# A change to a kernel

A Trainium2 kernel in raw Bass. Each change is traced through the code before it is run; then its result is given, and at the end why.

## The inputs

The reference program's inputs, by name, type and shape:

~~~text
L0_attn_x: float32 [4, 1024, 512]
L0_attn_wq: float32 [512, 512]
L0_attn_wk: float32 [512, 128]
L0_attn_wv: float32 [512, 128]
L0_attn_wo: float32 [512, 512]
L0_attn_gq: float32 [1, 4, 128]
L0_attn_gk: float32 [1, 128]
L0_ffn_gate_w: float32 [32, 512]
L0_ffn_bias: float32 [32]
L0_ffn_w_gate: float32 [32, 256, 512]
L0_ffn_w_up: float32 [32, 256, 512]
L0_ffn_w_down: float32 [32, 512, 256]
L0_ffn_sg: float32 [256, 512]
L0_ffn_su: float32 [256, 512]
L0_ffn_sd: float32 [512, 256]
~~~

## The kernel

This version passes the check below. Parts that the changes do not touch are left out, as marked.

~~~python
from contextlib import ExitStack
import numpy as np
import concourse.bass as bass
from concourse import mybir
F32 = mybir.dt.float32
F32R = mybir.dt.float32r
BF16 = mybir.dt.bfloat16
I32 = mybir.dt.int32
U32 = mybir.dt.uint32
ALU = mybir.AluOpType
ACT = mybir.ActivationFunctionType
AX = mybir.AxisListType
P = 128
B, SEQ, D = 4, 1024, 512
TOK = B * SEQ
NT = TOK // P
KB = D // P
E, TOPK, FF = 32, 6, 256
FB = FF // P
CAP = 192
HALF = CAP // 2
ROUTE_SCALE = 1.5
H, DH = 4, 128
# ... lines 24 to 34 stand in the diff
RING = 9
WGU, WDN = KB * 2 * FF, FB * D
WALL = WGU + WDN
NO_SLOT = 4000.0
SWIGLU_LIMIT = 10.0
LN_EPS, RMS_EPS = 1e-5, 1e-6
def split_products(pe, out, hi_lo_weights, hi_lo_moving, first, last):
    wh, wl = hi_lo_weights
    mh, ml = hi_lo_moving
    pe.matmul(out, wh, mh, start=first, stop=False)
    pe.matmul(out, wh, ml, start=False, stop=False)
    return pe.matmul(out, wl, mh, start=False, stop=last)
# ... lines 47 to 51 left out
def allocate_kept(nc, ctx):
    k = Kept()
    k.ffn_semaphores = []
    def sb(name, shape, dt):
        return ctx.enter_context(nc.sbuf_tensor(name, shape, dt))
# ... lines 57 to 63 left out
    k.shared_hi = sb("shared_hi", [P, WALL], F32R)
    k.shared_lo = sb("shared_lo", [P, WALL], F32R)
    k.router = sb("router", [P, KB, 3, E], F32R)
# ... lines 67 to 71 left out
def setup(nc, a, k, htab, accs):
    with ExitStack() as ctx:
        sb = lambda name, shape, dt: ctx.enter_context(nc.sbuf_tensor(name, shape, dt))
        sem = lambda name: ctx.enter_context(nc.semaphore(name))
# ... lines 76 to 81 left out
        zeros = sb("zeros", [HALF, ROW], F32)
        no_weights = sb("no_weights", [P, KB, E], F32)
        loaded, zeroed, dumps = sem("setup_loaded"), sem("setup_zeroed"), sem("setup_dumps")
        hi_ready = sem("setup_hi")
        with nc.Block() as block:
# ... lines 87 to 100 left out
            def _(pool):
                pool.memset(k.ones_bf[:, :], 1.0)
                pool.memset(no_weights[:, :, :], 0.0)
                pool.memset(k.ln_eps[:, :], LN_EPS)
                pool.memset(k.rms_eps[:, :], RMS_EPS)
                pool.memset(zeros[:, :], 0.0).then_inc(zeroed, 1)
            @block.scalar
            def _(act):
# ... lines 109 to 117 left out
                act.activation(k.wo_hi[:, :, :], raw_wo[:, :, :], ACT.Copy).then_inc(hi_ready, 1)
            @block.vector
            def _(dve):
                dve.wait_ge(hi_ready, 1)
                for lo, raw, hi in ((k.router[:, :, 1, :], raw_router[:, :, :], k.router[:, :, 0, :]),
                                    (k.shared_lo[:, :], raw_shared[:, :], k.shared_hi[:, :]),
# ... lines 124 to 130 stand in the diff
        sem = lambda name: own_semaphore(nc, k, f"{name}{n}")
        x = [sb(f"d_x{u}_", [P, GT, D], F32) for u in range(2)]
        h = [sb(f"d_h{u}_", [P, GT, D], F32) for u in range(2)]
        y = [sb(f"d_y{u}_", [P, GT, D], F32) for u in range(2)]
        stats = sb("d_stats", [P, GT, 6], F32)
# ... lines 136 to 143 stand in the diff
        in_lo = [sb(f"d_in_lo{u}_", [P, FB, GTOK], F32R) for u in range(2)]
        ps_t = [pb(f"d_ps_t{i}_") for i in range(2)]
        ps_gate = [pb(f"d_ps_gate{b}_") for b in range(FB)]
        ps_up = [pb(f"d_ps_up{b}_") for b in range(FB)]
        ps_down = [pb(f"d_ps_down{i}_") for i in range(2)]
        lg_t = sb("d_lg_t", [3 * E, GTOK], F32)
        x_loaded = [[sem(f"d_x_loaded{u}{m}_") for m in range(2)] for u in range(2)]
        h_stored = [sem(f"d_h_stored{u}_") for u in range(2)]
        y_stored = [sem(f"d_y_stored{u}_") for u in range(2)]
        stats_ready, std_ready, h_ready = sem("d_stats_ready"), sem("d_std_ready"), sem("d_h_ready")
        t_ready, t_hi, t_lo = sem("d_t_ready"), sem("d_t_hi"), sem("d_t_lo")
        lg_ready, lg_out, lg_turned, lg_taken = sem("d_lg_ready"), sem("d_lg_out"), sem("d_lg_turned"), sem("d_lg_taken")
        gu_ready, silu_ready, mul_ready = sem("d_gu_ready"), sem("d_silu_ready"), sem("d_mul_ready")
        ihi_ready, ilo_ready = sem("d_ihi_ready"), sem("d_ilo_ready")
        d_ready, y_done = sem("d_d_ready"), sem("d_y_done")
        gu_hi = k.shared_hi[:, 0:WGU].rearrange("p (k c) -> p k c", k=KB)
        gu_lo = k.shared_lo[:, 0:WGU].rearrange("p (k c) -> p k c", k=KB)
# ... lines 161 to 167 stand in the diff
            def _(sp):
                def load(g, u, m):
                    sp.dma_start(x[u][:, 2 * m:2 * m + 2, :], half(src, g, m)).then_inc(x_loaded[u][m], 16)
                for u in range(2):
                    sp.sem_inc(h_stored[u], 16)
                    sp.sem_inc(y_stored[u], 16)
                    for m in range(2):
# ... lines 175 to 198 stand in the diff
                    act.wait_ge(stats_ready, g + 1)
                    act.activation(std[u][:, :], mv[u][:, :, 1], ACT.Sqrt, bias=k.ln_eps[:, :]).then_inc(std_ready, 1)
                def turn(g, u):
                    for c in range(KB):
                        act.wait_ge(t_ready, 4 * g + c + 1)
                        act.activation(ht_hi[u][:, c, :], ps_t[c % 2][:, :], ACT.Copy).then_inc(t_hi, 1)
                    act.wait_ge(lg_ready, g + 1)
                    act.activation(lg_t[:, :], ps_t[0][0:3 * E, :], ACT.Copy).then_inc(lg_out, 1)
                def inner(g, u, b):
                    act.wait_ge(gu_ready, 2 * g + b + 1)
# ... lines 209 to 229 stand in the diff
                dve.sem_inc(mul_ready, 2)
                dve.sem_inc(y_done, 2)
                def take_stats(i, u):
                    for m in range(2):
                        dve.wait_ge(x_loaded[u][m], 16 * i + 16)
# ... lines 235 to 249 left out
                def turn(g, u):
                    for c in range(KB):
                        dve.wait_ge(t_hi, 4 * g + c + 1)
                        dve.tensor_tensor(ht_lo[u][:, c, :], ps_t[c % 2][:, :], ht_hi[u][:, c, :].bitcast(F32),
                                          ALU.subtract).then_inc(t_lo, 1)
                def take_logits(g):
                    dve.wait_ge(lg_turned, g + 1)
                    dve.tensor_scalar(logits[:, bass.ds(g * GT, GT), :],
                                      ps_t[1][:, 0:GT * 3 * E].rearrange("p (j c) -> p j c", j=GT)[:, :, 0:2 * E],
                                      1.0, None, ALU.mult).then_inc(lg_taken, 1)
                def inner(g, u, b):
                    dve.wait_ge(silu_ready, 2 * g + b + 1)
                    dve.tensor_tensor(inter[b][:, :], silu[b][:, :], ps_up[b][:, :], ALU.mult)
                    dve.drain()
                    dve.tensor_scalar(inter[b][:, :], inter[b][:, :], SWIGLU_LIMIT, -SWIGLU_LIMIT,
                                      ALU.min, ALU.max).then_inc(mul_ready, 1)
# ... lines 266 to 278 stand in the diff
                    def add_residual(j):
                        dve.wait_ge(d_ready, 4 * g + j + 1)
# ... lines 281 to 301 stand in the diff
                    pe.wait_ge(t_lo, 4 * g + c + 1)
                    for j in range(GT):
                        got = pe.transpose(ps_t[c % 2][:, j * P:(j + 1) * P], h[u][:, j, c * P:(c + 1) * P],
                                           k.ident[:, :])
                    got.then_inc(t_ready, 1)
                def router(g, u):
                    pe.wait_ge(t_lo, 4 * g + 4 + 2)
# ... lines 309 to 320 left out
                def gate_up(g, u, b):
                    pe.wait_ge(mul_ready, 2 * g + b + 1)
# ... lines 323 to 326 left out
                    got.then_inc(gu_ready, 1)
                def down(g, u, j, b):
                    pe.wait_ge(ilo_ready, 2 * g + b + 1)
                    if b == 0:
                        pe.wait_ge(y_done, 4 * g + j + 1)
                    tok = slice(j * P, (j + 1) * P)
                    got = split_products(pe, ps_down[j % 2][:, :], (in_hi[u][:, b, tok], in_lo[u][:, b, tok]),
# ... lines 334 to 370 stand in the diff
        sem = lambda name: own_semaphore(nc, k, f"{name}{n}")
# ... lines 372 to 406 stand in the diff
        counted, code_done = sem("r_counted"), sem("r_code_d")
        hots, ida, tabbed, tab_done = sem("r_hots"), sem("r_ida"), sem("r_tabbed"), sem("r_tab")
        turned = sem("r_turned")
        flat = lambda t: t[:, :, :].rearrange("p t e -> p (t e)")
        per_token = lambda ap: ap.rearrange("p (t o) -> p t o", o=1).to_broadcast(wide)
# ... lines 412 to 429 stand in the diff
                act.activation(t2[:, :, :], t1[:, :, :], ACT.Abs)
                act.drain()
# ... lines 432 to 476 stand in the diff
                dve.drain()
# ... lines 478 to 491 stand in the diff
                    dve.tensor_copy(by_expert(t2)[:, :, i * NT // 2:(i + 1) * NT // 2],
# ... lines 493 to 498 stand in the diff
                for i in range(2):
                    dve.tensor_tensor(t5[:, i * NT // 2:(i + 1) * NT // 2, :],
                                      ps_cum[i][:, :].rearrange("p (t e) -> p t e", e=E),
                                      by_expert(t4)[:, :, i * NT // 2:(i + 1) * NT // 2].rearrange("p e t -> p t e"),
                                      ALU.add)
                dve.drain()
# ... lines 505 to 538 stand in the diff
                dve.tensor_copy(idx[:, :], ps_cum[0][0:HALF, 0:2 * E])
# ... lines 540 to 548 stand in the diff
                    pe.matmul(ps_cum[i][:, :], k.upto_bf[:, :], cols, start=True, stop=True)
# ... lines 550 to 560 stand in the diff
                with pe.Fori(1, NT // 2 - 1) as i:
                    body(i, 0)
# ... lines 563 to 569 stand in the diff
        sb = lambda name, shape, dt: ctx.enter_context(nc.sbuf_tensor(f"{name}{n}", shape, dt))
        pb = lambda name: ctx.enter_context(nc.psum_tensor(f"{name}{n}", [P, 512], F32))
        sem = lambda name: own_semaphore(nc, k, f"{name}{n}")
        raw = [sb(f"e_raw{u}_", [P, WALL], F32) for u in range(2)]
        w_hi = [sb(f"e_w_hi{u}_", [P, WALL], F32R) for u in range(2)]
# ... lines 575 to 581 left out
        silu = sb("e_silu", [HALF, 2, FF], F32)
        inter = sb("e_inter", [HALF, 2, FF], F32)
        in_hi = sb("e_in_hi", [P, FB * CAP], F32R)
        in_lo = sb("e_in_lo", [P, FB * CAP], F32R)
        y = [[sb(f"e_y{u}{q}_", [HALF, D], F32) for q in range(2)] for u in range(2)]
        ps_t = [pb(f"e_ps_t{i}_") for i in range(2)]
        ps_gu = [pb(f"e_ps_gu{q}_") for q in range(2)]
        ps_in = pb("e_ps_in")
        ps_down = [pb(f"e_ps_down{q}_") for q in range(2)]
# ... lines 591 to 594 left out
        t_ready, t_hi, t_lo, col_done = sem("e_t_ready"), sem("e_t_hi"), sem("e_t_lo"), sem("e_col_done")
        gu_ready, silu_ready, mul_ready = sem("e_gu_ready"), sem("e_silu_ready"), sem("e_mul_ready")
        in_turned, ihi_ready, ilo_ready = sem("e_in_turned"), sem("e_ihi_ready"), sem("e_ilo_ready")
        d_ready, y_ready = sem("e_d_ready"), sem("e_y_ready")
# ... lines 599 to 815 left out
def attention(nc, a, k, src, dst):
    softmax_scale = DH ** -0.5
    HK = H + 1
    half = DH // 2
    with ExitStack() as ctx:
        sb = lambda name, shape, dt: ctx.enter_context(nc.sbuf_tensor(name, shape, dt))
        sem = lambda name: ctx.enter_context(nc.semaphore(name))
# ... lines 823 to 849 left out
        wide = [ctx.enter_context(nc.psum_tensor(f"a_wide{i}", [P, SEQ], F32)) for i in range(2)]
        bank = [ctx.enter_context(nc.psum_tensor(f"a_bank{i}", [P, 512], F32)) for i in range(4)]
        ps_t = [wide[0][:, 0:512], wide[0][:, 512:1024]]
# ... lines 853 to 856 left out
        loaded, seen = sem("a_loaded"), sem("a_seen_by_gpsimd")
        x_loaded = [sem(f"a_x_loaded{u}") for u in range(2)]
        stats_ready, std_ready, h_ready = sem("a_stats"), sem("a_std_ready"), sem("a_h_ready")
        t_ready, t_hi, t_lo = sem("a_t_ready"), sem("a_t_hi"), sem("a_t_lo")
# ... lines 861 to 867 left out
        out_ready, y_done = sem("a_out_ready"), sem("a_y_done")
        r_loaded = [sem(f"a_r_loaded{u}") for u in range(2)]
        y_stored = [sem(f"a_y_stored{u}") for u in range(2)]
# ... lines 871 to 899 left out
                def store(b, s):
                    row = sp.snap(b * SEQ + s * P)
                    sp.wait_ge(y_done, tiles0(b) + s + 1 + 1)
                    sp.dma_start(dst[bass.ds(row, P), :], res[s % 2][:, :]).then_inc(y_stored[s % 2], 16)
# ... lines 904 to 929 left out
                def root(b, j):
                    act.wait_ge(stats_ready, tiles0(b) + j + 1)
                    act.activation(std[j % 2][:, :], mv[j % 2][:, 1:2], ACT.Sqrt, bias=k.ln_eps[:, :]).then_inc(std_ready, 1)
                def turn(b, j):
                    act.wait_ge(t_ready, tiles0(b) + j + 1)
                    act.activation(ht[0][j % 2][:, :, :].rearrange("p k t -> p (k t)"), ps_t[j % 2],
                                   ACT.Copy).then_inc(t_hi, 1)
# ... lines 937 to 1015 left out
                def take_stats(b, j):
                    dve.wait_ge(x_loaded[j % 2], b * 16 * (NQ // 2) + 16 * (j // 2) + 16)
                    dve.bn_stats(stats[j % 2][:, :], x[j % 2][:, :])
# ... lines 1019 to 1023 left out
                def normalise(j):
                    dve.tensor_scalar(h[j % 2][:, :], x[j % 2][:, :], mv[j % 2][:, 0:1], rstd[j % 2][:, :],
                                      ALU.subtract, ALU.mult).then_inc(h_ready, 1)
                def turn(b, j):
                    dve.wait_ge(t_hi, tiles0(b) + j + 1)
                    dve.tensor_tensor(ht[1][j % 2][:, :, :].rearrange("p k t -> p (k t)"), ps_t[j % 2],
                                      ht[0][j % 2][:, :, :].rearrange("p k t -> p (k t)").bitcast(F32),
                                      ALU.subtract).then_inc(t_lo, 1)
# ... lines 1032 to 1092 left out
                def add_residual(b, s):
                    u = s % 2
                    dve.wait_ge(r_loaded[u], b * 16 * (NQ // 2) + 16 * (s // 2) + 16)
                    dve.wait_ge(out_ready, tiles0(b) + s + 1)
                    dve.tensor_tensor(res[u][:, :], ps_y, res[u][:, :], ALU.add).then_inc(y_done, 1)
# ... lines 1098 to 1187 left out
                def turn(b, j):
                    pe.wait_ge(h_ready, tiles0(b) + j + 1)
                    for c in range(KB):
                        got = pe.transpose(ps_t[j % 2][:, c * P:(c + 1) * P], h[j % 2][:, c * P:(c + 1) * P], k.ident[:, :])
                    got.then_inc(t_ready, 1)
# ... lines 1193 to 1292 left out
def build_program(nc, a, out):
    with ExitStack() as ctx:
        k = allocate_kept(nc, ctx)
        htab = nc.dram_tensor("htab", [ROWS, ROW], F32).ap()
        x1 = nc.dram_tensor("x_after_ffn", [ROWS, D], F32).ap()
        x2 = nc.dram_tensor("x_after_attention", [TOK, D], F32).ap()
        slot_dram = nc.dram_tensor("slot_table", [E * CAP], F32).ap()
# ... lines 1300 to 1308 stand in the diff
        ffn(1, x2, out)
def constants():
    tok = np.arange(TOK).reshape(NT, P)
# ... lines 1312 to 1320 stand in the diff
    turn = lambda t: np.ascontiguousarray(t.astype(np.float32).reshape(NQ, P, DH // 2).transpose(1, 0, 2))
    return {
        "ident": np.eye(P, dtype=np.float32),
# ... lines 1324 to 1333 stand in the diff
    }
def laid_out(x, wq, wk, wv, wo, gq, gk, gate_w, bias, w_gate, w_up, w_down, sg, su, sd):
    rows = lambda w, blocks: w.reshape(blocks, P, -1).transpose(1, 0, 2)
    whole = lambda g, u, d: np.concatenate(
        [rows(np.concatenate([g.T, u.T], 1), KB).reshape(P, WGU), rows(d.T, FB).reshape(P, WDN)], 1)
# ... lines 1339 to 1363 left out
    got = run_bass_kernel_spmd(nc, [arrays], core_ids=[0])
    return got.results[0]["out"][0:TOK].reshape(B, SEQ, D)
~~~

## The check

Each version is built for the chip and then run in the instruction-level simulator with its race detector on. The run must end, and the outputs must be finite and agree with the reference within bounds. A version can fail by a data race, a semaphore race, a deadlock, NaN or inf, wrong values, a read of memory that it has not written, or a refusal by the build. The simulator fills memory that was never written with NaN and refuses most reads of bytes that still belong to an earlier tile. The race detector takes semaphore waits and drains, with what follows from them, as order. Queue order serves between TensorE's matmuls and transposes, except in the row-tile case below; on another engine it does not order a compute instruction's write after an earlier compute instruction's read, whatever the distance. It also counts as data races, when nothing orders them, two engines on one PSUM bank and 32-partition quadrant, reads included; two matmuls from different row tiles of one tiling mode into one bank and quadrant; and two Pool instructions in which different Q7 cores both read or both write the same 16 partitions, the cores being counted from each operand's start partition. A wait on an engine's compute instruction covers its earlier compute instructions. Most reads of SBUF or PSUM bytes last written under another tensor's name are refused, padding included.

## Change 1, to the kernel above

~~~diff
--- before.py
+++ after.py
@@ -24,11 +24,14 @@
 GT = 4
 G = NT // GT
 GTOK = GT * P
+GA = 5
+HT_OF = {5: 1, 6: 0, 7: 2}
 SA, SB_ = 12, 16
 ROW = D + E
 DUMP = TOK
 ROWS = TOK + HALF
 EG = 8
+GE = E // EG
 NQ = SEQ // P
 HEADS = NQ * H
 EXP_AHEAD, SCORES_AHEAD = 5, 6
@@ -124,7 +127,7 @@
                                     (k.wqkv_lo[:, :, :], raw_qkv[:, :, :], k.wqkv_hi[:, :, :]),
                                     (k.wo_lo[:, :, :], raw_wo[:, :, :], k.wo_hi[:, :, :])):
                     dve.tensor_tensor(lo, raw, hi.bitcast(F32), ALU.subtract)
-def dense_ffn(nc, k, n, src, acc, htab, logits):
+def dense_ffn(nc, k, n, src, acc, htab, logits, ht_hi, ht_lo):
     with ExitStack() as ctx:
         sb = lambda name, shape, dt: ctx.enter_context(nc.sbuf_tensor(f"{name}{n}", shape, dt))
         pb = lambda name: ctx.enter_context(nc.psum_tensor(f"{name}{n}", [P, 512], F32))
@@ -136,8 +139,6 @@
         mv = [sb(f"d_mv{u}_", [P, GT, 2], F32) for u in range(2)]
         std = [sb(f"d_std{u}_", [P, GT], F32) for u in range(2)]
         rstd = [sb(f"d_rstd{u}_", [P, GT], F32) for u in range(2)]
-        ht_hi = [sb(f"d_ht_hi{u}_", [P, KB, GTOK], F32R) for u in range(2)]
-        ht_lo = [sb(f"d_ht_lo{u}_", [P, KB, GTOK], F32R) for u in range(2)]
         silu = [sb(f"d_silu{b}_", [P, GTOK], F32) for b in range(FB)]
         inter = [sb(f"d_inter{b}_", [P, GTOK], F32) for b in range(FB)]
         in_hi = [sb(f"d_in_hi{u}_", [P, FB, GTOK], F32R) for u in range(2)]
@@ -161,7 +162,7 @@
         dn_hi = k.shared_hi[:, WGU:].rearrange("p (k c) -> p k c", k=FB)
         dn_lo = k.shared_lo[:, WGU:].rearrange("p (k c) -> p k c", k=FB)
         group = lambda ap, g: ap[bass.ds(g * GTOK, GTOK), :].rearrange("(j p) d -> p j d", p=P)
-        last = G // 2 - 1
+        whole = GA // 2
         half = lambda ap, g, m: ap[bass.ds(g * GTOK + m * (GTOK // 2), GTOK // 2), :].rearrange("(j p) d -> p j d", p=P)
         with nc.Block() as block:
             @block.sync
@@ -175,24 +176,27 @@
                         load(u, u, m)
                 sp.wait_ge(h_ready, 1)
                 sp.dma_start(group(htab, 0)[:, :, 0:D], h[0][:, :, :]).then_inc(h_stored[0], 16)
-                def body(i, u, ahead=True, load_next=True):
+                def body(i, u, load_last=False):
                     g = 2 * i + u
-                    if ahead:
-                        sp.wait_ge(h_ready, g + 2)
-                        sp.dma_start(group(htab, g + 1)[:, :, 0:D], h[1 - u][:, :, :]).then_inc(h_stored[1 - u], 16)
+                    sp.wait_ge(h_ready, g + 2)
+                    sp.dma_start(group(htab, g + 1)[:, :, 0:D], h[1 - u][:, :, :]).then_inc(h_stored[1 - u], 16)
+                    if load_last:
+                        load(g + 3, 1 - u, 0)
+                        load(g + 3, 1 - u, 1)
                     for m in range(2):
                         sp.wait_ge(y_done, 4 * g + 2 * m + 2 + 2)
-                        if load_next:
-                            load(g + 2, u, m)
+                        load(g + 2, u, m)
                     sp.dma_start(group(acc, g), y[u][:, :, :]).then_inc(y_stored[u], 16)
-                with sp.Fori(0, last) as i:
+                with sp.Fori(0, whole) as i:
                     body(i, 0)
                     body(i, 1)
-                body(last, 0, load_next=False)
-                body(last, 1, ahead=False, load_next=False)
+                body(whole, 0, load_last=True)
+                for g in range(GA + 1, G):
+                    sp.wait_ge(h_ready, g + 1)
+                    sp.dma_start(group(htab, g)[:, :, 0:D], h[g % 2][:, :, :]).then_inc(h_stored[g % 2], 16)
                 for u in range(2):
                     sp.wait_ge(h_stored[u], 16 * (G // 2 + 1))
-                    sp.wait_ge(y_stored[u], 16 * (G // 2 + 1))
+                    sp.wait_ge(y_stored[u], 16 * ((GA + 1 - u) // 2 + 1))
             @block.scalar
             def _(act):
                 def root(g, u):
@@ -209,21 +213,22 @@
                     act.activation(silu[b][:, :], ps_gate[b][:, :], ACT.Silu).then_inc(silu_ready, 1)
                     act.wait_ge(mul_ready, 2 * g + b + 1 + 2)
                     act.activation(in_hi[u][:, b, :], inter[b][:, :], ACT.Copy).then_inc(ihi_ready, 1)
-                def body(i, u, ahead=True):
+                def body(i, u):
                     g = 2 * i + u
                     inner(g, u, 0)
-                    if ahead:
-                        root(g + 1, 1 - u)
+                    root(g + 1, 1 - u)
                     inner(g, u, 1)
-                    if ahead:
-                        turn(g + 1, 1 - u)
+                    turn(g + 1, 1 - u)
                 root(0, 0)
                 turn(0, 0)
-                with act.Fori(0, last) as i:
+                with act.Fori(0, whole) as i:
                     body(i, 0)
                     body(i, 1)
-                body(last, 0)
-                body(last, 1, ahead=False)
+                body(whole, 0)
+                for g in range(GA + 1, G):
+                    root(g, g % 2)
+                for g in range(GA + 1, G):
+                    turn(g, HT_OF[g])
             @block.vector
             def _(dve):
                 dve.sem_inc(t_lo, 2)
@@ -266,13 +271,11 @@
                     dve.wait_ge(ihi_ready, 2 * g + b + 1)
                     dve.tensor_tensor(in_lo[u][:, b, :], inter[b][:, :], in_hi[u][:, b, :].bitcast(F32),
                                       ALU.subtract).then_inc(ilo_ready, 1)
-                def body(i, u, ahead=True):
+                def body(i, u):
                     g = 2 * i + u
-                    if ahead:
-                        take_stats(i + u, 1 - u)
+                    take_stats(i + u, 1 - u)
                     inner(g, u, 0)
-                    if ahead:
-                        normalise(i + u, 1 - u)
+                    normalise(i + u, 1 - u)
                     take_logits(g)
                     inner(g, u, 1)
                     dve.wait_ge(y_stored[u], 16 * i + 16)
@@ -281,21 +284,26 @@
                         dve.scalar_tensor_tensor(y[u][:, j, :], ps_down[j % 2][:, :], 0.5, x[u][:, j, :],
                                                  ALU.mult, ALU.add).then_inc(y_done, 1)
                     for j in range(GT):
-                        if ahead:
-                            dve.wait_ge(t_hi, 4 * g + 4 + j + 1)
-                            dve.tensor_tensor(ht_lo[1 - u][:, j, :], ps_t[j % 2][:, :],
-                                              ht_hi[1 - u][:, j, :].bitcast(F32), ALU.subtract).then_inc(t_lo, 1)
+                        dve.wait_ge(t_hi, 4 * g + 4 + j + 1)
+                        dve.tensor_tensor(ht_lo[1 - u][:, j, :], ps_t[j % 2][:, :],
+                                          ht_hi[1 - u][:, j, :].bitcast(F32), ALU.subtract).then_inc(t_lo, 1)
                         if j:
                             add_residual(j - 1)
                     add_residual(GT - 1)
                 take_stats(0, 0)
                 normalise(0, 0)
                 turn(0, 0)
-                with dve.Fori(0, last) as i:
+                with dve.Fori(0, whole) as i:
                     body(i, 0)
                     body(i, 1)
-                body(last, 0)
-                body(last, 1, ahead=False)
+                body(whole, 0)
+                for g in range(GA + 1, G):
+                    take_stats(g // 2, g % 2)
+                    normalise(g // 2, g % 2)
+                for g in range(GA + 1, G):
+                    take_logits(g - 1)
+                    turn(g, HT_OF[g])
+                take_logits(G - 1)
             @block.tensor
             def _(pe):
                 def turn(g, u, c):
@@ -334,37 +342,41 @@
                                          (dn_hi[:, b, :], dn_lo[:, b, :]), b == 0, b == FB - 1)
                     if b == FB - 1:
                         got.then_inc(d_ready, 1)
-                def body(i, u, ahead=True):
+                def body(i, u):
                     g = 2 * i + u
                     gate_up(g, u, 0)
                     turn_logits(g)
                     gate_up(g, u, 1)
-                    if ahead:
-                        pe.wait_ge(h_ready, g + 2)
-                        pe.wait_ge(lg_taken, g + 1)
-                        turn(g + 1, 1 - u, 0)
-                        turn(g + 1, 1 - u, 1)
+                    pe.wait_ge(h_ready, g + 2)
+                    pe.wait_ge(lg_taken, g + 1)
+                    turn(g + 1, 1 - u, 0)
+                    turn(g + 1, 1 - u, 1)
                     down(g, u, 0, 0)
                     down(g, u, 1, 0)
                     for j in range(2):
                         down(g, u, j, 1)
-                        if ahead:
-                            turn(g + 1, 1 - u, j + 2)
+                        turn(g + 1, 1 - u, j + 2)
                     for j in range(2, GT):
                         for b in range(FB):
                             down(g, u, j, b)
-                    if ahead:
-                        router(g + 1, 1 - u)
+                    router(g + 1, 1 - u)
                 pe.wait_ge(h_ready, 1)
                 for c in range(KB):
                     turn(0, 0, c)
                 router(0, 0)
-                with pe.Fori(0, last) as i:
+                with pe.Fori(0, whole) as i:
                     body(i, 0)
                     body(i, 1)
-                body(last, 0)
-                body(last, 1, ahead=False)
-def route(nc, a, k, n, htab, logits, slot_dram, slots):
+                body(whole, 0)
+                for g in range(GA + 1, G):
+                    turn_logits(g - 1)
+                    pe.wait_ge(h_ready, g + 1)
+                    pe.wait_ge(lg_taken, g)
+                    for c in range(KB):
+                        turn(g, g % 2, c)
+                    router(g, HT_OF[g])
+                turn_logits(G - 1)
+def route(nc, a, k, n, src, acc, htab, logits, ht_hi, ht_lo, slot_dram, slots):
     with ExitStack() as ctx:
         sb = lambda name, shape, dt: ctx.enter_context(nc.sbuf_tensor(f"{name}{n}", shape, dt))
         pb = lambda name: ctx.enter_context(nc.psum_tensor(f"{name}{n}", [P, 512], F32))
@@ -372,35 +384,50 @@
         wide = [P, NT, E]
         t1, t2, t3, t4, t5 = (sb(f"r_t{i}_", wide, F32) for i in range(1, 6))
         score = sb("r_score", wide, F32)
-        small = sb("r_small", wide, U32)
         seg = sb("r_seg", wide, F32)
         mask = sb("r_mask", wide, F32)
         mask_bf = sb("r_mask_bf", wide, BF16)
         bias = sb("r_bias", [P, E], F32)
         top8 = sb("r_top8", [P, NT, 8], F32)
         per_tok = sb("r_per_tok", [P, NT], F32)
-        code = sb("r_code", wide, I32)
-        code_a = sb("r_code_a", wide, I32)
-        code_b = sb("r_code_b", wide, I32)
-        slot_a = sb("r_slot_a", wide, F32)
-        slot_b = sb("r_slot_b", wide, F32)
-        iota_a = sb("r_iota_a", [P, SA], F32)
-        iota_b = sb("r_iota_b", [P, SB_], F32)
-        tok_id = sb("r_tok_id", [P, NT], F32)
-        diag = sb("r_diag", [EG * SA, EG, SB_], F32)
+        slot_a = sb("r_slot_a", wide, BF16)
+        slot_b = sb("r_slot_b", wide, BF16)
+        raw_a = sb("r_raw_a", [P, SA, E], F32)
+        raw_b = sb("r_raw_b", [P, SB_, E], F32)
+        iota_a = sb("r_iota_a", [P, SA, E], BF16)
+        iota_b = sb("r_iota_b", [P, SB_, E], BF16)
+        part_id = sb("r_part_id", [P, 1], F32)
+        tile_id = sb("r_tile_id", [P, NT], F32)
+        diag = sb("r_diag", [SA * EG, SB_, EG], F32)
         dump = sb("r_dump", [HALF, 1], F32)
-        hot_a = [sb(f"r_hot_a{u}_", [P, E, SA], F32) for u in range(2)]
-        id_a = [sb(f"r_id_a{u}_", [P, E * SA], F32R) for u in range(2)]
-        hot_b = [sb(f"r_hot_b{u}_", [P, E * SB_], F32R) for u in range(2)]
-        picked = sb("r_picked", [EG * SA, E // EG, EG, SB_], F32)
-        table = sb("r_table", [EG * SA, E // EG, SB_], F32)
-        table2 = sb("r_table2", [EG * SA, E // EG, SB_], F32)
+        hot_a = [sb(f"r_hot_a{u}_", [P, GE, SA, EG], BF16) for u in range(2)]
+        part_a = [sb(f"r_part_a{u}_", [P, GE, SA, EG], BF16) for u in range(2)]
+        tile_a = [sb(f"r_tile_a{u}_", [P, GE, SA, EG], BF16) for u in range(2)]
+        hot_b = [sb(f"r_hot_b{u}_", [P, SB_, E], BF16) for u in range(2)]
+        picked = sb("r_picked", [SA * EG, GE, SB_, EG], F32)
+        table = sb("r_table", [SA * EG, GE, SB_], F32)
+        table2 = sb("r_table2", [SA * EG, GE, SB_], F32)
         rows = sb("r_rows", [2 * E, HALF], F32)
         idx = sb("r_idx", [HALF, 2 * E], F32)
         off = sb("r_off", [HALF, 2 * E], F32)
         ps_cum = [pb(f"r_ps_cum{i}_") for i in range(2)]
         ps_tot = [pb(f"r_ps_tot{i}_") for i in range(2)]
-        ps_tab = [pb(f"r_ps_tab{i}_") for i in range(E // EG)]
+        ps_tab = pb("r_ps_tab")
+        xs = [sb(f"r_xs{u}_", [P, GT, D], F32) for u in range(2)]
+        silu, inter = sb("r_silu", [P, GTOK], F32), sb("r_inter", [P, GTOK], F32)
+        in_hi, in_lo = sb("r_in_hi", [P, FB, GTOK], F32R), sb("r_in_lo", [P, FB, GTOK], F32R)
+        ps_gate, ps_up, ps_down = pb("r_ps_gate"), pb("r_ps_up"), pb("r_ps_down")
+        gu_hi = k.shared_hi[:, 0:WGU].rearrange("p (k c) -> p k c", k=KB)
+        gu_lo = k.shared_lo[:, 0:WGU].rearrange("p (k c) -> p k c", k=KB)
+        dn_hi = k.shared_hi[:, WGU:].rearrange("p (k c) -> p k c", k=FB)
+        dn_lo = k.shared_lo[:, WGU:].rearrange("p (k c) -> p k c", k=FB)
+        group = lambda ap, g: ap[g * GTOK:(g + 1) * GTOK, :].rearrange("(j p) d -> p j d", p=P)
+        x_loaded, y_stored = [sem(f"r_x_loaded{u}_") for u in range(2)], [sem(f"r_y_stored{u}_") for u in range(2)]
+        gu_ready, silu_ready, mul_ready = sem("r_gu_ready"), sem("r_silu_ready"), sem("r_mul_ready")
+        ihi_ready, ilo_ready = sem("r_ihi_ready"), sem("r_ilo_ready")
+        d_ready, y_done = sem("r_d_ready"), sem("r_y_done")
+        iotas, seen, idt = sem("r_iotas"), sem("r_seen_by_gpsimd"), sem("r_idt")
+        hotb = sem("r_hotb")
         loaded, w_stored, t_stored, t_read = sem("r_loaded"), sem("r_w_stored"), sem("r_t_stored"), sem("r_t_read")
         lg_sum, exp_done, poly, ln_done = sem("r_lg_sum"), sem("r_exp"), sem("r_poly"), sem("r_ln")
         sp_done, score_done, mask_done, w_done = sem("r_sp"), sem("r_score_d"), sem("r_mask_d"), sem("r_w")
@@ -412,18 +439,35 @@
         with nc.Block() as block:
             @block.sync
             def _(sp):
-                for dst, src in ((bias[:, :], a["bias"]), (seg[:, :, :], a["seg"]), (iota_a[:, :], a["iota_a"]),
-                                 (iota_b[:, :], a["iota_b"]), (tok_id[:, :], a["tok_id"]),
+                for dst, from_ in ((bias[:, :], a["bias"]), (seg[:, :, :], a["seg"]), (raw_a[:, :, :], a["iota_a"]),
+                                 (raw_b[:, :, :], a["iota_b"]), (tile_id[:, :], a["tile_id"]), (part_id[:, :], a["part_id"]),
                                  (diag[:, :, :], a["diag"]), (dump[:, :], a["dump"])):
-                    sp.dma_start(dst, src).then_inc(loaded, 16)
+                    sp.dma_start(dst, from_).then_inc(loaded, 16)
+                for g in range(GA, GA + 2):
+                    sp.dma_start(xs[(g - GA) % 2][:, :, :], group(src, g)).then_inc(x_loaded[(g - GA) % 2], 16)
+                def store(g):
+                    sp.wait_ge(y_done, 4 * (g - GA) + 4)
+                    sp.dma_start(group(acc, g), xs[(g - GA) % 2][:, :, :]).then_inc(y_stored[(g - GA) % 2], 16)
+                store(GA)
+                sp.wait_ge(y_stored[0], 16)
+                sp.dma_start(xs[0][:, :, :], group(src, GA + 2)).then_inc(x_loaded[0], 16)
+                store(GA + 1)
                 sp.wait_ge(w_done, 1)
                 with nc.allow_non_contiguous_dma(reason="32 weights behind each row of tokens"):
                     sp.dma_start(htab[0:TOK, D:ROW].rearrange("(t p) e -> p t e", p=P), t1[:, :, :]).then_inc(w_stored, 16)
+                store(GA + 2)
                 sp.wait_ge(tab_done, 1)
-                sp.dma_start(slot_dram.rearrange("(g r b) -> r g b", g=E // EG, b=SB_), table2[:, :, :]).then_inc(t_stored, 16)
+                sp.dma_start(slot_dram.rearrange("(g r b) -> r g b", g=GE, b=SB_), table2[:, :, :]).then_inc(t_stored, 16)
                 sp.wait_ge(t_stored, 16)
-                sp.dma_start(rows[:, :], slot_dram.rearrange("(q s) -> q s", s=HALF)).then_inc(t_read, 16)
+                by_half = slot_dram.rearrange("(g h a e b) -> h g e a b", g=GE, h=2, e=EG, b=SB_)
+                for half in range(2):
+                    for g in range(GE):
+                        at = half * E + g * EG
+                        sp.dma_start(rows[at:at + EG, :].rearrange("e (a b) -> e a b", b=SB_),
+                                     by_half[half, g, :, :, :]).then_inc(t_read, 16)
                 sp.wait_ge(w_stored, 16)
+                sp.wait_ge(y_stored[0], 32)
+                sp.wait_ge(y_stored[1], 16)
             @block.scalar
             def _(act):
                 act.wait_ge(lg_sum, 1)
@@ -432,45 +476,94 @@
                 act.activation(t3[:, :, :], t2[:, :, :], ACT.Exp, scale=-1.0).then_inc(exp_done, 1)
                 act.drain()
                 act.activation(t4[:, :, :], t3[:, :, :], ACT.Ln, bias=1.0).then_inc(ln_done, 1)
+                def inner(g, b):
+                    at = FB * (g - GA) + b
+                    act.wait_ge(gu_ready, at + 1)
+                    act.activation(silu[:, :], ps_gate[:, :], ACT.Silu).then_inc(silu_ready, 1)
+                    act.wait_ge(mul_ready, at + 1)
+                    act.activation(in_hi[:, b, :], inter[:, :], ACT.Copy).then_inc(ihi_ready, 1)
+                act.wait_ge(loaded, 16 * 8)
+                act.activation(iota_a[:, :, :], raw_a[:, :, :], ACT.Copy)
+                act.activation(iota_b[:, :, :], raw_b[:, :, :], ACT.Copy).then_inc(iotas, 1)
+                inner(GA, 0)
                 act.wait_ge(sp_done, 1)
                 act.activation(score[:, :, :], t5[:, :, :], ACT.Sqrt).then_inc(score_done, 1)
-                act.wait_ge(w_done, 1)
+                inner(GA, 1)
+                for g in range(GA + 1, G):
+                    for b in range(FB):
+                        inner(g, b)
                 with act.Fori(0, NT // 2) as i:
                     for u in range(2):
                         act.wait_ge(hots, 2 * i + u + 1)
                         act.wait_ge(tabbed, 2 * i + u + 1)
-                        act.activation(id_a[u][:, :], hot_a[u][:, :, :].rearrange("p e s -> p (e s)"), ACT.Copy,
-                                       scale=tok_id[:, bass.ds(2 * i + u, 1)]).then_inc(ida, 1)
+                        act.activation(tile_a[u][:, :, :, :], hot_a[u][:, :, :, :], ACT.Copy,
+                                       scale=tile_id[:, bass.ds(2 * i + u, 1)]).then_inc(ida, 1)
+            @block.gpsimd
+            def _(pool):
+                for g in range(GA, G):
+                    for b in range(FB):
+                        pool.wait_ge(ihi_ready, FB * (g - GA) + b + 1)
+                        pool.tensor_tensor(in_lo[:, b, :], inter[:, :], in_hi[:, b, :].bitcast(F32),
+                                           ALU.subtract).then_inc(ilo_ready, 1)
+                pool.wait_ge(loaded, 16 * 8)
+                with pool.Fori(0, NT // 2) as i:
+                    for u in range(2):
+                        pool.wait_ge(hots, 2 * i + u + 1)
+                        pool.wait_ge(tabbed, 2 * i + u + 1)
+                        pool.sem_inc(seen, 1)
+                        pool.tensor_scalar(part_a[u][:, :, :, :], hot_a[u][:, :, :, :], part_id[:, :], 1.0,
+                                           ALU.mult, ALU.mult).then_inc(idt, 1)
             @block.vector
             def _(dve):
+                def inner(g, b):
+                    at = FB * (g - GA) + b
+                    dve.wait_ge(silu_ready, at + 1)
+                    if at:
+                        dve.wait_ge(ilo_ready, at)
+                    dve.tensor_tensor(inter[:, :], silu[:, :], ps_up[:, :], ALU.mult)
+                    dve.drain()
+                    dve.tensor_scalar(inter[:, :], inter[:, :], SWIGLU_LIMIT, -SWIGLU_LIMIT,
+                                      ALU.min, ALU.max).then_inc(mul_ready, 1)
+                def add_residual(g, j):
+                    u = (g - GA) % 2
+                    dve.wait_ge(x_loaded[u], 16 * ((g - GA) // 2) + 16)
+                    dve.wait_ge(d_ready, 4 * (g - GA) + j + 1)
+                    dve.scalar_tensor_tensor(xs[u][:, j, :], ps_down[:, :], 0.5, xs[u][:, j, :],
+                                             ALU.mult, ALU.add).then_inc(y_done, 1)
                 dve.tensor_tensor(t1[:, :, :], logits[:, :, 0:E], logits[:, :, E:2 * E], ALU.add).then_inc(lg_sum, 1)
                 dve.wait_ge(exp_done, 1)
                 dve.tensor_scalar(t5[:, :, :], t3[:, :, :], 1.0 / 3.0, -0.5, ALU.mult, ALU.add)
-                dve.tensor_scalar(small[:, :, :], t3[:, :, :], 0.01, None, ALU.is_lt)
+                small = flat(mask).bitcast(U32)
+                dve.tensor_scalar(small, flat(t3), 0.01, None, ALU.is_lt)
                 dve.drain()
                 dve.tensor_tensor(t2[:, :, :], t5[:, :, :], t3[:, :, :], ALU.mult)
                 dve.drain()
                 dve.scalar_tensor_tensor(t5[:, :, :], t2[:, :, :], 1.0, t3[:, :, :], ALU.add, ALU.mult)
                 dve.wait_ge(ln_done, 1)
                 dve.drain()
-                dve.copy_predicated(flat(t4), flat(small), flat(t5))
+                dve.copy_predicated(flat(t4), small, flat(t5))
                 dve.drain()
                 dve.scalar_tensor_tensor(t5[:, :, :], t1[:, :, :], 0.0, t4[:, :, :], ALU.max, ALU.add).then_inc(sp_done, 1)
+                inner(GA, 0)
                 dve.wait_ge(score_done, 1)
-                dve.wait_ge(loaded, 16 * 7)
+                dve.wait_ge(loaded, 16 * 8)
                 dve.tensor_tensor(t1[:, :, :], score[:, :, :],
                                   bias[:, :].rearrange("p (o e) -> p o e", o=1).to_broadcast(wide), ALU.add)
                 dve.drain()
                 for t in range(NT):
                     dve.max(top8[:, t, :], t1[:, t, :])
+                    if t == 3:
+                        inner(GA, 1)
+                    if t % 8 == 7 and t > 8:
+                        add_residual(GA, t // 8 - 1)
                 dve.drain()
                 sixth = top8[:, :, TOPK - 1:TOPK].to_broadcast(wide)
                 dve.tensor_tensor(t2[:, :, :], t1[:, :, :], sixth, ALU.is_gt)
                 dve.tensor_tensor(t3[:, :, :], t1[:, :, :], sixth, ALU.is_equal)
-                dve.drain()
+                add_residual(GA, 3)
                 dve.tensor_reduce(per_tok[:, :], t2[:, :, :], AX.X, ALU.add)
                 dve.tensor_tensor_scan(flat(t4), flat(seg), flat(t3), 0.0, ALU.mult, ALU.add)
-                dve.drain()
+                inner(GA + 1, 0)
                 dve.tensor_tensor(t5[:, :, :], t4[:, :, :], per_token(per_tok[:, :]), ALU.add)
                 dve.drain()
                 dve.scalar_tensor_tensor(t4[:, :, :], t5[:, :, :], float(TOPK), t3[:, :, :], ALU.is_le, ALU.mult)
@@ -478,14 +571,18 @@
                 dve.tensor_tensor(mask[:, :, :], t4[:, :, :], t2[:, :, :], ALU.add)
                 dve.drain()
                 dve.tensor_copy(mask_bf[:, :, :], mask[:, :, :]).then_inc(mask_done, 1)
+                inner(GA + 1, 1)
                 dve.tensor_tensor(t1[:, :, :], score[:, :, :], mask[:, :, :], ALU.mult)
                 dve.drain()
                 dve.tensor_reduce(per_tok[:, :], t1[:, :, :], AX.X, ALU.add)
+                add_residual(GA + 1, 0)
                 dve.drain()
                 dve.reciprocal(top8[:, :, 0:1].rearrange("p t o -> p (t o)"), per_tok[:, :])
                 dve.drain()
                 dve.scalar_tensor_tensor(t1[:, :, :], t1[:, :, :], ROUTE_SCALE * 0.5,
                                          top8[:, :, 0:1].to_broadcast(wide), ALU.mult, ALU.mult).then_inc(w_done, 1)
+                for j in range(1, GT):
+                    add_residual(GA + 1, j)
                 dve.wait_ge(counted, 1)
                 by_expert = lambda t: flat(t).rearrange("p (e t) -> p e t", t=NT)
                 for i in range(2):
@@ -493,6 +590,7 @@
                                     ps_tot[i][:, :].rearrange("p (t e) -> p e t", e=E))
                 dve.drain()
                 dve.tensor_tensor_scan(flat(t3), flat(seg), flat(t2), 0.0, ALU.mult, ALU.add)
+                inner(GA + 2, 0)
                 dve.drain()
                 dve.tensor_tensor(t4[:, :, :], t3[:, :, :], t2[:, :, :], ALU.subtract)
                 dve.drain()
@@ -505,34 +603,40 @@
                 dve.scalar_tensor_tensor(t2[:, :, :], t5[:, :, :], float(CAP), mask[:, :, :], ALU.is_le, ALU.mult)
                 dve.drain()
                 dve.scalar_tensor_tensor(t3[:, :, :], t5[:, :, :], -1.0 - NO_SLOT, t2[:, :, :], ALU.add, ALU.mult)
-                dve.drain()
-                dve.tensor_scalar(code[:, :, :], t3[:, :, :], NO_SLOT, None, ALU.add)
-                dve.drain()
-                dve.tensor_scalar(code_a[:, :, :], code[:, :, :], 4, None, ALU.arith_shift_right)
-                dve.tensor_scalar(code_b[:, :, :], code[:, :, :], SB_ - 1, None, ALU.bitwise_and)
-                dve.drain()
-                dve.tensor_copy(slot_a[:, :, :], code_a[:, :, :])
-                dve.tensor_copy(slot_b[:, :, :], code_b[:, :, :])
+                inner(GA + 2, 1)
+                dve.drain()
+                code, code_a, code_b = (flat(t).bitcast(I32) for t in (t2, t4, t5))
+                dve.tensor_scalar(code, flat(t3), NO_SLOT, None, ALU.add)
+                dve.drain()
+                dve.tensor_scalar(code_a, code, 4, None, ALU.arith_shift_right)
+                dve.tensor_scalar(code_b, code, SB_ - 1, None, ALU.bitwise_and)
+                dve.drain()
+                dve.tensor_copy(flat(slot_a), code_a)
+                dve.tensor_copy(flat(slot_b), code_b)
+                add_residual(GA + 2, 0)
+                dve.wait_ge(iotas, 1)
                 dve.drain()
                 with dve.Fori(0, NT // 2) as i:
                     for u in range(2):
                         t = 2 * i + u
                         dve.wait_ge(tabbed, 2 * i + u + 1)
-                        dve.tensor_tensor(hot_b[u][:, :].rearrange("p (e s) -> p e s", e=E),
-                                          slot_b[:, bass.ds(t, 1), :].rearrange("p o e -> p e o").to_broadcast([P, E, SB_]),
-                                          iota_b[:, :].rearrange("p (o s) -> p o s", o=1).to_broadcast([P, E, SB_]),
-                                          ALU.is_equal)
-                        dve.tensor_tensor(hot_a[u][:, :, :],
-                                          slot_a[:, bass.ds(t, 1), :].rearrange("p o e -> p e o").to_broadcast([P, E, SA]),
-                                          iota_a[:, :].rearrange("p (o s) -> p o s", o=1).to_broadcast([P, E, SA]),
+                        dve.tensor_tensor(hot_a[u][:, :, :, :],
+                                          slot_a[:, bass.ds(t, 1), :].rearrange("p o (g e) -> p g o e", g=GE)
+                                          .to_broadcast([P, GE, SA, EG]),
+                                          iota_a[:, :, :].rearrange("p s (g e) -> p g s e", g=GE),
                                           ALU.is_equal).then_inc(hots, 1)
+                        dve.tensor_tensor(hot_b[u][:, :, :], slot_b[:, bass.ds(t, 1), :].to_broadcast([P, SB_, E]),
+                                          iota_b[:, :, :], ALU.is_equal).then_inc(hotb, 1)
+                for j in range(1, GT):
+                    add_residual(GA + 2, j)
                 dve.wait_ge(tabbed, NT + 2)
                 for g in range(E // EG):
-                    dve.tensor_tensor(picked[:, g, :, :], ps_tab[g][0:EG * SA, 0:EG * SB_].rearrange("p (e s) -> p e s", e=EG),
+                    dve.tensor_tensor(picked[:, g, :, :],
+                                      ps_tab[0:SA * EG, g * EG * SB_:(g + 1) * EG * SB_].rearrange("p (s e) -> p s e", e=EG),
                                       diag[:, :, :], ALU.mult)
                 dve.drain()
                 for g in range(E // EG):
-                    dve.tensor_reduce(table[:, g, :], picked[:, g, :, :].rearrange("p e s -> p s e"), AX.X, ALU.add)
+                    dve.tensor_reduce(table[:, g, :], picked[:, g, :, :], AX.X, ALU.add)
                 dve.drain()
                 dve.tensor_scalar(table2[:, :, :], table[:, :, :], float(DUMP), None, ALU.add).then_inc(tab_done, 1)
                 dve.wait_ge(turned, 1)
@@ -540,9 +644,35 @@
                 dve.drain()
                 dve.tensor_scalar(off[:, :], idx[:, :], float(DUMP), dump[:, :], ALU.is_ge, ALU.mult)
                 dve.drain()
-                dve.tensor_tensor(slots[:, :], idx[:, :], off[:, :], ALU.add)
+                in_halves = lambda t: t[:, :].rearrange("s (h e) -> s h e", h=2)
+                dve.tensor_tensor(slots[:, :].rearrange("s (e h) -> s h e", h=2), in_halves(idx), in_halves(off), ALU.add)
             @block.tensor
             def _(pe):
+                def gate_up(g, b):
+                    at = FB * (g - GA) + b
+                    if at:
+                        pe.wait_ge(mul_ready, at)
+                    for bank, col in ((ps_gate, b * P), (ps_up, FF + b * P)):
+                        for c in range(KB):
+                            got = split_products(pe, bank[:, :], (gu_hi[:, c, col:col + P], gu_lo[:, c, col:col + P]),
+                                                 (ht_hi[HT_OF[g]][:, c, :], ht_lo[HT_OF[g]][:, c, :]), c == 0, c == KB - 1)
+                    got.then_inc(gu_ready, 1)
+                def down(g, j):
+                    at = 4 * (g - GA) + j
+                    if at:
+                        pe.wait_ge(y_done, at)
+                    pe.wait_ge(ilo_ready, FB * (g - GA) + FB)
+                    tok = slice(j * P, (j + 1) * P)
+                    for b in range(FB):
+                        got = split_products(pe, ps_down[:, :], (in_hi[:, b, tok], in_lo[:, b, tok]),
+                                             (dn_hi[:, b, :], dn_lo[:, b, :]), b == 0, b == FB - 1)
+                    got.then_inc(d_ready, 1)
+                gate_up(GA, 0)
+                gate_up(GA, 1)
+                for j in range(GT):
+                    down(GA, j)
+                gate_up(GA + 1, 0)
+                gate_up(GA + 1, 1)
                 pe.wait_ge(mask_done, 1)
                 for i in range(2):
                     cols = flat(mask_bf)[:, i * 512:(i + 1) * 512]
@@ -550,11 +680,21 @@
                     got = pe.matmul(ps_tot[i][:, :], k.ones_bf[:, :], cols, start=True, stop=True)
                 got.then_inc(counted, 1)
                 pe.sem_inc(tabbed, 2)
+                for j in range(GT):
+                    down(GA + 1, j)
+                gate_up(GA + 2, 0)
+                gate_up(GA + 2, 1)
+                down(GA + 2, 0)
                 def body(i, u, first=False, last=False):
                     pe.wait_ge(ida, 2 * i + u + 1)
+                    pe.wait_ge(idt, 2 * i + u + 1)
+                    pe.wait_ge(hotb, 2 * i + u + 1)
                     for g in range(E // EG):
-                        got = pe.matmul(ps_tab[g][0:EG * SA, 0:EG * SB_], id_a[u][:, g * EG * SA:(g + 1) * EG * SA],
-                                        hot_b[u][:, g * EG * SB_:(g + 1) * EG * SB_], start=first, stop=last)
+                        of_group = lambda t: t[:, g, :, :].rearrange("p s e -> p (s e)")
+                        b_of_group = hot_b[u][:, :, g * EG:(g + 1) * EG]
+                        out = ps_tab[0:SA * EG, g * EG * SB_:(g + 1) * EG * SB_]
+                        pe.matmul(out, of_group(tile_a[u]), b_of_group, start=first, stop=False)
+                        got = pe.matmul(out, of_group(part_a[u]), b_of_group, start=False, stop=last)
                     got.then_inc(tabbed, 1)
                 body(0, 0, first=True)
                 body(0, 1)
@@ -563,7 +703,9 @@
                     body(i, 1)
                 body(NT // 2 - 1, 0)
                 body(NT // 2 - 1, 1, last=True)
-                pe.wait_ge(t_read, 16)
+                for j in range(1, GT):
+                    down(GA + 2, j)
+                pe.wait_ge(t_read, 16 * 2 * GE)
                 pe.transpose(ps_cum[0][0:HALF, 0:2 * E], rows[:, :], k.ident[0:2 * E, 0:2 * E]).then_inc(turned, 1)
 def routed_experts(nc, a, k, n, htab, acc, slots):
     with ExitStack() as ctx:
@@ -1300,9 +1442,13 @@
         setup(nc, a, k, htab, (x1, out))
         def ffn(n, src, acc):
             with nc.sbuf_tensor(f"slots{n}", [HALF, 2 * E], U32) as slots:
-                with nc.sbuf_tensor(f"logits{n}", [P, NT, 2 * E], F32) as logits:
-                    dense_ffn(nc, k, n, src, acc, htab, logits)
-                    route(nc, a, k, n, htab, logits, slot_dram, slots)
+                with ExitStack() as shared:
+                    sb = lambda name, shape, dt: shared.enter_context(nc.sbuf_tensor(f"{name}{n}", shape, dt))
+                    logits = sb("logits", [P, NT, 2 * E], F32)
+                    ht_hi = [sb(f"ht_hi{u}_", [P, KB, GTOK], F32R) for u in range(3)]
+                    ht_lo = [sb(f"ht_lo{u}_", [P, KB, GTOK], F32R) for u in range(3)]
+                    dense_ffn(nc, k, n, src, acc, htab, logits, ht_hi, ht_lo)
+                    route(nc, a, k, n, src, acc, htab, logits, ht_hi, ht_lo, slot_dram, slots)
                 routed_experts(nc, a, k, n, htab, acc, slots)
         ffn(0, a["x"], x1)
         attention(nc, a, k, x1, x2)
@@ -1312,9 +1458,9 @@
     part, col = np.arange(P)[:, None], np.arange(P)[None, :]
     seg = np.ones((P, NT, E), np.float32)
     seg[:, :, 0] = 0.0
-    diag = np.zeros((EG * SA, EG, SB_), np.float32)
-    for g in range(EG):
-        diag[g * SA:(g + 1) * SA, g, :] = 1.0
+    diag = np.zeros((SA, EG, SB_, EG), np.float32)
+    for e in range(EG):
+        diag[:, e, :, e] = 1.0
     dims = np.arange(DH // 2)
     ang = np.power(np.float32(2500.0), (-dims / (DH // 2)).astype(np.float32)).astype(np.float32)
     rad = np.arange(SEQ).astype(np.float32)[:, None] * ang[None, :]
@@ -1324,10 +1470,11 @@
         "causal": np.where(col > part, np.float32(-1e30), np.float32(0)).astype(np.float32),
         "upto": (part <= col).astype(np.float32),
         "seg": seg,
-        "iota_a": np.broadcast_to(np.arange(SA, dtype=np.float32), (P, SA)).copy(),
-        "iota_b": np.broadcast_to(np.arange(SB_, dtype=np.float32), (P, SB_)).copy(),
-        "tok_id": (tok.T - DUMP).astype(np.float32),
-        "diag": diag,
+        "iota_a": np.broadcast_to(np.arange(SA, dtype=np.float32)[:, None], (P, SA, E)).copy(),
+        "iota_b": np.broadcast_to(np.arange(SB_, dtype=np.float32)[:, None], (P, SB_, E)).copy(),
+        "part_id": np.arange(P, dtype=np.float32)[:, None].copy(),
+        "tile_id": np.broadcast_to((tok[:, 0] - DUMP).astype(np.float32), (P, NT)).copy(),
+        "diag": diag.reshape(SA * EG, SB_, EG),
         "dump": np.arange(HALF, dtype=np.float32)[:, None].copy(),
         "cos": turn(np.cos(rad)),
         "sin": np.concatenate([turn(-np.sin(rad)), turn(np.sin(rad))], 2),
~~~

### Trace

Step 1, inventory in diff order.
- Constants: `GA = 5`, `HT_OF`, `GE = 4`.
- `dense_ffn`: `ht_hi`/`ht_lo` become arguments. Groups 0..4 get full bodies; groups 5..7 get no full body, but stats, root, normalise, turn, router and logits. SP, ACT, DVE and PE tails are rewritten.
- `route`: new arguments. Scratch moves into `t2`, `t4`, `t5`, `mask`; bf16 one-hots `hot_a`, `part_a`, `tile_a`, `hot_b`; four `ps_tab` banks become one. Groups 5..7 of the dense FFN are woven in with `xs`, `silu`, `inter`, `in_hi`, `in_lo`, `ps_gate`, `ps_up`, `ps_down` and new semaphores. Pool gets a program. The table goes to DRAM in a new order and is read back by 8 DMAs.
- `ffn` and `constants`: three `ht` pairs, new iotas, ids and `diag`.

Step 2, dense SP loads. Trips i=0,1 load groups 2,3,4,5. `body(2, 0, load_last=True)` loads 7 into `x[1]`, then 6 into `x[0]`. Could load 7 overwrite group 5 before it is normalised? SP has waited `h_ready >= 6`, and group 5's normalise makes that increment. `take_stats(3, 0)` and `take_stats(3, 1)` wait for 64, and each semaphore receives four loads. The final waits are `y_stored[0]` 64 (initial 16 plus groups 0, 2, 4), `y_stored[1]` 48 (16 plus 1, 3) and `h_stored` 80. All are reachable.

Step 3, dense tails. DVE normalises 6 and 7 before turning them. `h[1]` still held group 5, but body g=4 already waited `t_hi` up to 24, so PE has read it. For g=6 PE does `turn_logits(5)`, waits `lg_taken >= 6`, turns, and calls `router(6, 0)`. DVE does `take_logits(5)`, then `turn(6, 0)`; ACT runs both roots, then turns. No cycle: DVE's normalise needs the roots, not the turns of 6 and 7. Is `ht[0]` free for group 6? PE's `gate_up(4)` precedes its transpose in PE order, and ACT waits `t_ready >= 25`. Group 7 goes to `ht[2]`, and group 5 stays in `ht[1]`. The insides of `normalise` and `turn_logits` are left out.

Step 4, space. PSUM in `route`: 2+2+1+3 = 8 banks. SBUF in `route`: about 84,992 bytes of its own, 49,152 for `ht`, 8,192 for `logits`, 256 for `slots`, 26,112 for the shown kept tensors, together about 168,700 of about 212,800. The remaining kept tensors (`wqkv`, `wo`, `ident` and others) are in left-out lines, so the total cannot be formed. It may be tight, and this stays a risk.

Step 5, woven FFN in `route`. With at=0..5, `gate_up` waits `mul_ready >= at`, so `silu`, `ps_gate` and `ps_up` are consumed. DVE waits `ilo_ready >= at` before rewriting `inter`, which covers Pool's read and, through `ihi_ready`, ACT's. Can ACT overwrite `in_hi` while `down` reads it? `gate_up(6, 0)` follows all `down(5, j)` on PE, and `gate_up(7, 0)` follows `down(6, j)`. ACT waits on their `gu_ready`, so those reads are finished. `ps_down` is guarded by `y_done >= at`. `xs[0]` is reloaded only after `y_stored[0] >= 16`. Pool touches no PSUM.

Step 6, removed DVE drains. `t2` is written, then `t3`, then comes `add_residual(GA, 3)` instead of a drain, then `dve.tensor_reduce(per_tok[:, :], t2[:, :, :], ...)`. The waits inside `add_residual` concern PE and an earlier DMA, so they do not cover `t2`. This is a read after write with two instructions between; the scan's read of `t3` also has two between. The Trainium skill's VectorE page reports that one intervening DVE op removed the stale read on the chip. Whether the detector accepts that distance is not certain, so a race remains possible here. `inner(GA + 1, 0)` contains a drain, so `t4` and `per_tok` are covered.

Step 7, scratch reuse. `small` lives in `mask` until `copy_predicated`, a drain follows, and `mask` is written much later. `code` in `t2`, `code_a` in `t4` and `code_b` in `t5` are all written after the drains that follow their last reads. Values: `NO_SLOT` 4000 gives row 250, exact in bf16 and matching no iota; partition 0..127 and tile values -4096..-128 in steps of 128 are exact too.

Step 8, one-hot loop semaphores. `tabbed` starts at 2. For t=2, DVE, ACT and Pool wait for 3, which PE's t=0 matmul gives after `ida`, `idt` and `hotb` reached 1. At t=31 the wait is for 32. The end wait `NT + 2` is 34 = 2+32. Both `hot_a` readers are covered through PE.

Step 9, `ps_tab`. Output g covers partitions 0..95, columns 128g..128g+127 of one 2 KiB bank. `body(0, 0, first=True)` issues for each g:
`pe.matmul(out, of_group(tile_a[u]), b_of_group, start=first, stop=False)` and then the `part_a` matmul with `start=False`.
Do disjoint columns protect the groups from each other's start? The Trainium skill's PSUM page states that a start matmul clears the written bits of the whole bank in the quadrants written. All four outputs write the same three quadrants.
By hand:
- g=0 start: clears, writes columns 0..127; `part_a` adds.
- g=1 start: clears all bits, including 0..127; writes 128..255.
- g=2 start: clears; writes 256..383.
- g=3 start: clears; writes 384..511. Only these bits are set afterwards.
`body(0, 1)`, start False: for g=0 the bits are clear, so the `tile_a` matmul overwrites tile 0's sum and sets the bits; `part_a` then adds. The same happens for g=1 and g=2. Group 3 accumulates correctly. A middle trip, t=16, adds everywhere, and t=31 also adds.
So tile 0's contribution is lost for experts 0..23.

Step 10, consequence. A lost slot sums to 0, and `table2` adds `DUMP`, so that slot points at a dump row. Tokens 0..127 lose their routed experts among 0..23. `first=True` occurs in this one body only, and nothing zeroes the bank and writes tile 0 again. All numbers stay finite. The old code had one bank per group.

Step 11, read-back. The DRAM order is g, a (12), e, b. Split as h=2, a=6, one half is 6*16 = 96 = `HALF`. Eight DMAs give `t_read` 128 = 16*2*4. The final rearrange from (h e) to (e h) restores the order. `diag` row a*8+e selects column e, matching lhs columns (s e).

Step 12, weighing. The cleared bits in `ps_tab` act on every schedule and lose most of tile 0's routing. The missing drain of step 6 and the unseen SBUF total are only possible faults. Wrong values are forecast.

Verdict before the run: it gives wrong values (chance of passing: 4 in 100).

### Result

The version failed with a data race.

~~~text
RaceCondition: Single-core race (core 0)
READ(r_t2_0) without proper synchronization with prior op WRITE(r_t2_0) which is DVE instruction #246, but this READ is only synchronized with DVE instructions through #245.
Prior Instruction I-1460 : DVE TensorTensor out=[dt.float32@r_t2_0_set:[[1024, 128], [1, 1024]]] in=[dt.float32@r_t1_0_set:[[1024, 128], [1, 1024]], dt.float32@r_top80_set+5:[[256, 128], [8, 32], [0, 32]]] op=AluOpType.is_gt 
Current Instruction I-1465 : DVE TensorReduce out=[dt.float32@r_per_tok0_set:[[32, 128], [1, 32]]] in=[dt.float32@r_t2_0_set:[[1024, 128], [32, 32], [1, 32]]] op=AluOpType.add axis=AxisListType.X 
~~~

## Trying a fix

Step 6 found it: I-1460, DVE #246, writes `r_t2_0`; I-1465 reads it while synchronized only through #245. A drain restored after `add_residual(GA, 3)` covers `t2` and `t3`. Step 9's separate fault is also mended: only group 0 may start in `ps_tab`.

~~~diff
--- before.py
+++ after.py
@@ -562,4 +562,5 @@
                 dve.tensor_tensor(t3[:, :, :], t1[:, :, :], sixth, ALU.is_equal)
                 add_residual(GA, 3)
+                dve.drain()
                 dve.tensor_reduce(per_tok[:, :], t2[:, :, :], AX.X, ALU.add)
                 dve.tensor_tensor_scan(flat(t4), flat(seg), flat(t3), 0.0, ALU.mult, ALU.add)
@@ -694,5 +695,5 @@
                         b_of_group = hot_b[u][:, :, g * EG:(g + 1) * EG]
                         out = ps_tab[0:SA * EG, g * EG * SB_:(g + 1) * EG * SB_]
-                        pe.matmul(out, of_group(tile_a[u]), b_of_group, start=first, stop=False)
+                        pe.matmul(out, of_group(tile_a[u]), b_of_group, start=first and g == 0, stop=False)
                         got = pe.matmul(out, of_group(part_a[u]), b_of_group, start=False, stop=last)
                     got.then_inc(tabbed, 1)
~~~

The drain orders both mask writes before the reduction and the scan; the other replaced drains have one inside `inner` or beside it. With a single start, group 0 clears the bank's bits and groups 1 to 3 overwrite their own clear columns, so tile 0 survives. No count or space changes, and the build already fitted. The remaining risks are a later race hidden by the first, or a fault in the left-out lines. Chance of passing: 83 in 100.

The patched version stopped with an error in the simulator.

~~~text
RuntimeError: I-1904: start=False matmul into r_ps_tab0 outside an open accumulation group in that PSUM bank (none started, already stopped, or the data belongs to another group): missing start=True?
~~~

### A second try, on top of the first

The race is gone; the first try's `ps_tab` patch fell short and brought this refusal at I-1904. Two defects remain. `start=first and g == 0` opens only columns 0..127, while groups 1 to 3 rely on cleared bits outside any started output. At `last=True`, `stop=last` on the `part_a` matmul of group 0 stops the bank's group before groups 1 to 3 issue `start=False` matmuls. The message lists none started and already stopped together, so it does not tell which matmul is I-1904; the early stop is the likelier. A repair has to give the bank one group that opens and closes over all 512 columns. A matmul with a zero moving operand does both. `mask_bf` is free for the zeros once DVE has waited for `counted`, and the `hotb` wait brings them to PE.

~~~diff
--- before.py
+++ after.py
@@ -616,4 +616,5 @@
                 dve.tensor_copy(flat(slot_b), code_b)
                 add_residual(GA + 2, 0)
+                dve.tensor_scalar(flat(mask_bf)[:, 0:512], flat(mask)[:, 0:512], 0.0, None, ALU.mult)
                 dve.wait_ge(iotas, 1)
                 dve.drain()
@@ -691,10 +692,16 @@
                     pe.wait_ge(idt, 2 * i + u + 1)
                     pe.wait_ge(hotb, 2 * i + u + 1)
+                    all_groups = ps_tab[0:SA * EG, 0:GE * EG * SB_]
+                    lhs = tile_a[u][:, 0, :, :].rearrange("p s e -> p (s e)")
+                    if first:
+                        pe.matmul(all_groups, lhs, flat(mask_bf)[:, 0:512], start=True, stop=False)
                     for g in range(E // EG):
                         of_group = lambda t: t[:, g, :, :].rearrange("p s e -> p (s e)")
                         b_of_group = hot_b[u][:, :, g * EG:(g + 1) * EG]
                         out = ps_tab[0:SA * EG, g * EG * SB_:(g + 1) * EG * SB_]
-                        pe.matmul(out, of_group(tile_a[u]), b_of_group, start=first and g == 0, stop=False)
-                        got = pe.matmul(out, of_group(part_a[u]), b_of_group, start=False, stop=last)
+                        pe.matmul(out, of_group(tile_a[u]), b_of_group, start=False, stop=False)
+                        got = pe.matmul(out, of_group(part_a[u]), b_of_group, start=False, stop=False)
+                    if last:
+                        got = pe.matmul(all_groups, lhs, flat(mask_bf)[:, 0:512], start=False, stop=True)
                     got.then_inc(tabbed, 1)
                 body(0, 0, first=True)
~~~

The opening matmul writes zeros and sets the bits of all 512 columns, so every later product adds; the closing one adds zero and carries the last `tabbed` increment, so the count stays 34. `tile_a` is finite and written by then, and no space is added. The remaining risks are group bookkeeping that refuses partial outputs inside a wider group, and a later race that neither run reached. Chance of passing: 82 in 100.

The patched version passed the check.

The run confirms the drain and the two hunks of the second try together, not on a chip. The drain of the first try removed the race, since the next run got past it; the second try's hunks removed the refusal, and neither hunk was tested alone. "A repair has to give the bank one group that opens and closes over all 512 columns" and "Two defects remain" claim too much: neither the full-width opening nor the full-width close is shown to be needed, and starting group 0 alone is sound by the PSUM page, though the simulator may refuse it. By that page a stop has no observable effect on the chip either, so against the first try the zero matmuls only satisfy the simulator's bookkeeping. That the early stop brought the refusal stays an inference, since the message does not say which matmul is I-1904.

## Why change 1 failed

The check takes waits and drains as order for a read after a write on DVE; intervening instructions give none. The first version's `dve.drain()` before `dve.tensor_reduce(per_tok[:, :], t2[:, :, :], AX.X, ALU.add)` supplied that order for `t2` and `t3`.

The PSUM page supplies the second rule: a start clears the written bits of the whole bank in the quadrants written, so four starts on one bank undo each other's. One bank per group protected the first version. The simulator is stricter than those bits: it wants the `start=False` matmuls here inside an open accumulation group. One start before all the products and one stop after them, both here on full-width matmuls with zeros, meet both rules.

Harm from the missing drain on a chip is unclear and not run. The VectorE page says that the pipeline flush does not make a same-engine read after write safe, yet in its measured cases one intervening DVE op removed the stale read. Two compute instructions stand between here, and the page gives no guarantee for that.

The trace in hindsight. Step 6 found the exact pair but left it as "Whether the detector accepts that distance is not certain". The check's text names waits and drains as order, with queue order serving TensorE. The `is_equal` and the residual's `scalar_tensor_tensor` count for nothing, so the race was certain. Step 12 then ranked it among "only possible faults" and put wrong values first, though the race detector stops the run before the table matmuls.

Steps 9 and 10 stand by the PSUM page's bank-wide clearing: four starts in one bank lose tile 0 for experts 0..23. No run shows those wrong values, and the second message leaves it open whether the simulator would have refused one of those matmuls instead. The patched version does not have the fault: one start matmul over all 512 columns precedes every group's products, and all later matmuls into `ps_tab` have `start=False`.

Step 4 left the SBUF total as a risk; the versions were built and reached the simulator, so the space sufficed.

To carry over. When a `dve.drain()` is replaced by interleaved work, list each later read of a tensor written before it and each later write of a tensor read or written before it, and look for a wait or drain inside the new work that covers the earlier read or write. Under this check, DVE instructions in between give no order, whatever a chip measurement suggests. When several outputs with disjoint columns accumulate at the same time in one PSUM bank and the same quadrants, let only the first matmul issued there start. For this simulator, where it checks accumulation groups as it did here, also keep every `start=False` matmul between that start and the stop; a full-width start and stop with zeros is one way that passed.
